# A change to a kernel

A Trainium2 kernel in raw Bass. Each change is traced through the code before it is run; then its result is given, and at the end why.

## The inputs

From the reference program:

~~~python
kernel_name = 'mk_prb_d1_jaxref_r2_887869'
_drawn_inputs = setup_inputs
def setup_inputs(seed: int=0):
    np.random.seed(seed)
    _w = jnp.asarray
    def _L0_attn_setup():
        import jax, jax.numpy as jnp
        import numpy as np
        HIDDEN = 1024
        NUM_HEADS = 16
        HEAD_DIM = HIDDEN // NUM_HEADS
        key = jax.random.key(seed)
        ks = jax.random.split(key, 5)
        B, S, H = (2, 1024, HIDDEN)
        qkv_bound = float(np.sqrt(6.0 / (H + 3 * H)))
        out_bound = float(np.sqrt(6.0 / (H + H)))
        return {'x': jax.random.normal(ks[0], (B, S, H), dtype=jnp.float32), 'W_qkv': jax.random.uniform(ks[1], (3 * H, H), minval=-qkv_bound, maxval=qkv_bound, dtype=jnp.float32), 'b_qkv': jnp.zeros((3 * H,), dtype=jnp.float32), 'W_out': jax.random.uniform(ks[2], (H, H), minval=-out_bound, maxval=out_bound, dtype=jnp.float32), 'b_out': jnp.zeros((H,), dtype=jnp.float32)}
    _L0_attn_in = _L0_attn_setup()
    def _L0_ffn_setup():
        import jax, jax.numpy as jnp
        import numpy as np
        FP8 = jnp.float8_e4m3fn
        key = jax.random.key(seed)
        k1, k2 = jax.random.split(key)
        input1 = jax.random.normal(k1, (2, 2048, 1024), dtype=jnp.float32)
        input2 = jax.random.normal(k2, (1024, 1024), dtype=jnp.float32)
        scale = jnp.array(0.5, dtype=jnp.float32)
        scale1 = jnp.array(0.5, dtype=jnp.float32)
        return {'input1': input1, 'input2': input2, 'scale': scale, 'scale1': scale1}
    _L0_ffn_in = _L0_ffn_setup()
    _d = {'L0_attn_x': _L0_attn_in['x'], 'L0_attn_W_qkv': _L0_attn_in['W_qkv'], 'L0_attn_b_qkv': _L0_attn_in['b_qkv'], 'L0_attn_W_out': _L0_attn_in['W_out'], 'L0_attn_b_out': _L0_attn_in['b_out'], 'L0_ffn_input2': _L0_ffn_in['input2'], 'L0_ffn_scale': _L0_ffn_in['scale'], 'L0_ffn_scale1': _L0_ffn_in['scale1']}
    _x0 = _d['L0_attn_x']
    _d['L0_attn_x'] = jax.random.normal(jax.random.fold_in(jax.random.key(seed), 1), (4, 1024, 1024), dtype=_x0.dtype)
    del _x0
    return _d
def setup_inputs(seed=0):
    import zlib
    import numpy as np
    out = dict(_drawn_inputs(seed))
    spreads = {'L0_attn_b_qkv': (0.0, 0.8), 'L0_attn_b_out': (0.0, 2.0)}
    factors = {'L0_attn_W_qkv': 8.0, 'L0_attn_W_out': 8.0}
    for name, (base, spread) in spreads.items():
        noise = np.random.default_rng([zlib.crc32(name.encode()), seed]).standard_normal(out[name].shape)
        drawn = base * np.exp(spread * noise) if base else spread * noise
        out[name] = jnp.asarray(drawn.astype(out[name].dtype))
    for name, factor in factors.items():
        out[name] = (out[name] * factor).astype(out[name].dtype)
    return out
~~~

## The kernel

This version passes the check below. Parts that the changes do not touch are left out, as marked.

~~~python
import concourse.bass as bass
from concourse import mybir
from contextlib import ExitStack
B, S, H = 4, 1024, 1024
HEADS, D = 16, 64
PAIRS = HEADS // 2
T = 128
NT = S // T
CH = 512
VW = 2 * D + 2
ST_UNITS = [
    [(0, 0, 512)],
    [(1, 128, 384), (3, 384, 128)],
    [(2, 256, 256), (6, 768, 256)],
    [(0, 512, 512)], [(1, 512, 512)], [(2, 512, 512)], [(3, 512, 512)],
    [(4, 512, 512)],
    [(5, 640, 384), (7, 896, 128)],
]
MAX_UNITS = [
    [(0, 0, 128), (2, 0, 384)],
    [(1, 0, 256), (5, 512, 256)],
    [(3, 0, 512)],
    [(4, 0, 512)],
    [(4, 512, 128), (6, 512, 384)],
    [(5, 0, 512)],
    [(6, 0, 512)],
    [(7, 0, 512)],
    [(7, 512, 512)],
]
NU = len(ST_UNITS)
SEGS = 4
def block_at(kb, qt):
    for u, parts in enumerate(ST_UNITS):
        off = 0
        for k, q0, w in parts:
            if k == kb and q0 <= qt * T < q0 + w:
                return u, off + qt * T - q0
            off += w
    raise ValueError((kb, qt))
def pair_steps(with_next, with_x):
    plan = []
    def spread(steps, start, every):
        plan.extend((start + i * every, step) for i, step in enumerate(steps))
    spread([("max", 1, u) for u in range(NU)], 2, 3)
    spread([("mt", 1, 0), ("mr", 1, 0)], 32, 5)
    spread([("st", 0, u) for u in range(NU)], 4, 4.5)
    spread([("pv", 0, 0), ("pv", 0, 1)], 22, 5)
    spread([("pv", 0, 2), ("pv", 0, 3)], 49, 4)
    spread([("st", 1, u) for u in range(NU)], 46, 4.4)
    spread([("pv", 1, 0), ("pv", 1, 1)], 68, 5)
    spread([("pv", 1, 2), ("pv", 1, 3)], 93, 4)
    spread([("ot", t, 0) for t in range(0, NT, 2)], 98, 0.5)
    if with_next:
        spread([("proj", n, s) for n in range(4) for s in range(SEGS)], 0, 3.6)
        spread([("max", 2, u) for u in range(NU)], 74, 2.3)
        spread([("mt", 2, 0), ("mr", 2, 0)], 96, 3)
    if with_x:
        x_at = 30 if with_next else 4
        spread([("xs", 0, 0), ("xn", 0, 0)], x_at, 8)
        spread([("xf", 0, 0), ("xf", 1, 0)], x_at + 20, 5)
        spread([("xm", 0, 0)], x_at + 28, 0)
        spread([("xb", 0, 0)], x_at + 64, 0)
    return [step for _, step in sorted(plan)]
def first_steps():
    out = [("ffn", t, half) for t in range(NT) for half in range(2)]
    v = [("v", t, half) for t in range(NT) for half in range(2)]
    out += v[:5] + [("proj", n, s) for n in range(4) for s in range(SEGS)]
    v = v[5:]
    mx = [("max", 2, u) for u in range(NU)] + [("mt", 2, 0)]
    out.append(v.pop(0))
    while v or mx:
        if v:
            out.append(v.pop(0))
        if mx:
            out.append(mx.pop(0))
    return out + [("mr", 2, 0)]
def is_unit(step):
    kind = step[0]
    return kind in ("max", "mt", "ot", "xf", "xb", "ffn", "v")
def has_hi(step):
    return is_unit(step) and step[0] not in ("max", "xb", "ffn")
def units(steps):
    return sum(map(is_unit, steps))
def his(steps):
    return sum(map(has_hi, steps))
W_ORDER = [24 + i for i in range(NT)] + [8 * g + p for p in range(PAIRS) for g in range(3)]
W_PRO, HI_PRO = 1 + 3 * NT + 2 * len(W_ORDER), 2 * NT + 2 * len(W_ORDER)
class Count:
    def __init__(self, f, out_units, with_x):
        self.first = f(first_steps())
        self.pair = f(pair_steps(True, with_x))
        self.last = f(pair_steps(False, with_x))
        self.at_out = self.first + (PAIRS - 1) * self.pair + self.last
        self.all = self.at_out + out_units
U = [Count(units, 2 * NT, x) for x in (False, True)]
HI = [Count(his, 0, x) for x in (False, True)]
assert U[0].pair % 3 == 0 and U[1].pair % 3 == 0 and U[1].all % 3 == 0
SHIFT = 32768.0
NEG = -1.0e30
def block_kernel(nc, x, w_qkv, b_qkv, w_out, b_out, w2, scale, scale1, out):
    fp32, f16, bf16 = mybir.dt.float32, mybir.dt.float16, mybir.dt.bfloat16
    u32 = mybir.dt.uint32
    ALU = mybir.AluOpType
    ACT = mybir.ActivationFunctionType
    AX = mybir.AxisListType
    w_d = nc.dram_tensor("w_split", (4 * NT, T, 2 * NT * T), f16, kind="Internal").ap()
    w2_d = nc.dram_tensor("w2_quantised", (NT, T, H), bf16, kind="Internal").ap()
    xs_d = nc.dram_tensor("x_split", (B * NT, T, 2 * NT * T), f16, kind="Internal").ap()
    xq_d = nc.dram_tensor("x_quantised", (B * NT, T, NT * T), bf16, kind="Internal").ap()
    y_d = nc.dram_tensor("ffn_part", (B * NT, T, H), fp32, kind="Internal").ap()
# ... lines 111 to 113 left out
    with ctx:
        def sem(name):
            return ctx.enter_context(nc.semaphore(name))
        def small(name, shape, dt):
            return ctx.enter_context(nc.sbuf_tensor(name, shape, dt))
        xs_r = small("xs_region", [T, 8192], fp32)
        v_r = small("v_region", [T, NT * HEADS * VW // 2], fp32)
        w_r = small("wqk_region", [T, 4096], fp32)
        s_r = small("stack_region", [T, 8192], fp32)
        p_r = small("p_region", [T, NU * CH], fp32)
        o_r = small("ot_region", [T, 8192], fp32)
        wo_r = small("wo_region", [T, 8192], fp32)
# ... lines 126 to 136 left out
        bias = small("biases", [T, 3, NT], fp32)
        sc = small("scalars", [T, 104], fp32)
        def tiles16(region, dt=f16):
            return region.bitcast(dt).rearrange("p (g l k f) -> p g l k f", l=2, k=NT, f=T)
        xs = tiles16(xs_r[:, :])
        WV = tiles16(o_r[:, :])
        WO = tiles16(wo_r[:, :])
        wqk = tiles16(w_r[:, :])
        V = v_r[:, :].bitcast(f16).rearrange("p (t h w) -> p t h w", t=NT, h=HEADS)
        w2q = w_r[:, :].bitcast(bf16).rearrange("p (k n) -> p k n", k=NT)
        P = p_r[:, :].bitcast(f16).rearrange("p (u l q) -> p u l q", u=NU, l=2)
        xq = p_r[:, 0:4096].bitcast(bf16).rearrange("p (t k f) -> p t k f", t=NT, k=NT)
        OT = o_r[:, :].bitcast(f16).rearrange("p (l g t) -> p l g t", l=2, g=PAIRS)
        stk = s_r[:, :].bitcast(f16).rearrange("p (r w t) -> p r w t", r=2, w=8)
        QA = [[stk[:, r, 2 * h, :] for h in range(2)] for r in range(2)]
        QB = [[stk[:, r, 2 * h + 1, :] for h in range(2)] for r in range(2)]
        KA = [[stk[:, r, 4 + h, :] for h in range(2)] for r in range(2)]
        KB = [[stk[:, r, 6 + h, :] for h in range(2)] for r in range(2)]
# ... lines 155 to 163 left out
        qk32 = [wo_r[:, 7168 + CH * i:7168 + CH * (i + 1)] for i in range(2)]
        raw = [reg[:, 1024 * i:1024 * i + 1024] for reg in (xs_r, v_r, s_r, o_r) for i in range(NT)]
        w2t, w2y, w2m, w2q32 = (w_r[:, 1024 * i:1024 * i + 1024] for i in range(4))
        w2b = w_r[:, 0:512].bitcast(bf16)
        wst = tiles16(p_r[:, 0:4096])
        col = {}
        def s_(name, n=1):
            if name not in col:
                col[name] = (sum(w for _, w in col.values()), n)
            a, w = col[name]
            return sc[:, a:a + w]
        WK = [ctx.enter_context(nc.psum_tensor(f"work{i}", [T, CH], fp32)) for i in range(3)]
        ST = [ctx.enter_context(nc.psum_tensor(f"scores{i}", [T, CH], fp32)) for i in range(3)]
        PV = ctx.enter_context(nc.psum_tensor("pv", [T, CH], fp32))
        PJ = ctx.enter_context(nc.psum_tensor("proj", [T, CH], fp32))
        work_full = sem("work_full")
        work_hi = sem("work_hi")
        work_free = sem("work_free")
# ... lines 182 to 188 left out
        pj_free = sem("pj_free")
# ... lines 190 to 193 left out
        stage_dma = [sem(f"stage_dma{i}") for i in range(2)]
# ... lines 195 to 203 left out
        wv_dma, wo_dma, w2q_dma = sem("wv_dma"), sem("wo_dma"), sem("w2q_dma")
        bout_dma = sem("bout_dma")
        raw_dma = [sem(f"raw_dma{i}") for i in range(NT)]
        misc_dma = sem("misc_dma")
        w2_dma = sem("w2_dma")
        w2_st = sem("w2_st")
        w_st = [sem(f"w_st{i}") for i in range(4)]
# ... lines 211 to 218 left out
        q_y, q_m, q_done = sem("q_y"), sem("q_m"), sem("q_done")
        w2_y, w2_m, w2_done = sem("w2_y"), sem("w2_m"), sem("w2_done")
# ... lines 221 to 223 left out
            def __init__(self, eng, s):
                self.eng, self.s, self.base, self.n = eng, s, 0, 0
            def step(self, ins):
                ins.then_inc(self.s, 1)
                self.n += 1
                self.eng.wait_ge(self.s, self.base + self.n)
        def until(eng, s, value):
            eng.wait_ge(s, value)
            eng.sem_inc(held, 1)
        def at(i):
            return slice(i, i + 1) if isinstance(i, int) else bass.ds(i, 1)
        def batches(eng, body):
            with eng.Fori(0, B - 1) as b:
                body(b, True)
            body(B - 1, False)
        def pairs(eng, body):
            with eng.Fori(0, PAIRS // 2 - 1) as j:
                for r in range(2):
                    body(2 * j + r, r, j, True, True)
            body(PAIRS - 2, 0, PAIRS // 2 - 1, True, False)
            body(PAIRS - 1, 1, PAIRS // 2 - 1, False, False)
        block = ctx.enter_context(nc.Block())
        @block.sync
        def _(sp):
# ... lines 248 to 250 left out
            def load_x(k, slot):
                sp.dma_start(xt[slot], x_t[k, :, :]).then_inc(x_dma[slot], 16)
            def store_x(k, free):
                until(sp, work_free, free)
                sp.dma_start(xs_d[k, :, :], wo_r[:, 5632:6656].bitcast(f16)).then_inc(xs_st, 16)
                sp.dma_start(xq_d[k, :, :], xqs).then_inc(xq_st, 16)
            load_x(0, 0)
            for t in range(NT):
                if t < NT - 1:
                    load_x(t + 1, (t + 1) % 2)
                if t == 0:
                    sp.dma_start(w2t, w2[0:T, :]).then_inc(w2_dma, 16)
                store_x(t, 3 + 1 + 3 * (t + 1))
            for i, w in enumerate(W_ORDER):
                if i % 4 == 3:
                    t = i // 4
                    sp.wait_ge(w2_done, t + 1)
                    sp.dma_start(w2_d[t, :, :], w2b).then_inc(w2_st, 16)
                    if t < NT - 1:
                        sp.wait_ge(w2_st, 16 * (t + 1))
                        sp.dma_start(w2t, w2[(t + 1) * T:(t + 2) * T, :]).then_inc(w2_dma, 16)
                sp.wait_ge(work_free, 3 + 1 + 3 * NT + 2 * (i + 1))
                sp.dma_start(w_d[w, :, :], p_r[:, 1024 * (i % 4):1024 * (i % 4) + 1024].bitcast(f16))\
                  .then_inc(w_st[i % 4], 16)
            sp.wait_ge(w2_st, 16 * NT)
            for q in w_st:
                sp.wait_ge(q, 16 * len(W_ORDER) // 4)
            def load_batch(b):
                until(sp, xs_st, (b + 1) * NT * 16)
                until(sp, xq_st, (b + 1) * NT * 16)
                sp.dma_start(xs_r[:, :].bitcast(f16).rearrange("p (t n) -> p t n", t=NT),
                             xs_d[bass.ds(b * NT, NT), :, :].rearrange("t p n -> p t n")).then_inc(xs_dma, 16)
            def load_quantised(b):
                sp.dma_start(p_r[:, 0:4096].bitcast(bf16).rearrange("p (t n) -> p t n", t=NT),
                             xq_d[bass.ds(b * NT, NT), :, :].rearrange("t p n -> p t n")).then_inc(xq_dma, 16)
                sp.dma_start(w2q, w2_d.rearrange("k p n -> p k n")).then_inc(w2q_dma, 16)
                sp.dma_start(bout, b_out.rearrange("(a n) -> a n", a=1).to_broadcast((T, H)))\
                  .then_inc(bout_dma, 16)
                for t in range(2):
                    sp.dma_start(xr[t], x_t[b * NT + t, :, :]).then_inc(xr_dma[t], 16)
            def load_pair(p, slot):
                for i in range(2):
                    sp.dma_start(w_r[:, 2048 * slot + 1024 * i:2048 * slot + 1024 * i + 1024].bitcast(f16),
                                 w_d[p + NT * i, :, :]).then_inc(w_dma[slot], 16)
            def stacks(n, r, gp):
                s, c = n % 2, slice((n % 2) * CH, (n % 2) * CH + CH)
                until(sp, pj_lo, 2 + gp * 4 + n + 1)
                for h in range(2):
                    rows = slice(D * h, D * h + D)
                    hi, lo = stage[rows, s, 0, :], stage[rows, s, 1, :]
                    if n < 2:
                        todo = [(stk[0:D, r, 2 * h:2 * h + 2, c], stage[rows, s, :, :]), (QA[r][h][D:T, c], hi)]
                    else:
                        todo = [(stk[0:D, r, 4 + h:8:2, c], stage[rows, s, 0:1, :].to_broadcast((D, 2, CH))),
                                (KA[r][h][D:T, c], lo)]
                    for dst, src in todo:
                        sp.dma_start(dst, src).then_inc(stage_dma[s], 16)
            sp.wait_ge(work_full, W_PRO)
            load_batch(0)
            load_quantised(0)
            def batch(b, with_x):
                n = U[with_x]
                base = b * U[1].all + W_PRO
                until(sp, work_full, base)
                sp.dma_start(o_r[:, :].bitcast(f16).rearrange("p (g n) -> p g n", g=NT),
                             w_d[2 * NT:3 * NT, :, :].rearrange("g p n -> p g n")).then_inc(wv_dma, 16)
                if with_x:
                    load_x((b + 1) * NT, 0)
                u = 0
                for step in first_steps():
                    kind, a, c = step
                    u += is_unit(step)
                    if kind == "ffn":
                        until(sp, work_free, base + 3 + u)
                        sp.dma_start(y_d[b * NT + a, :, c * CH:(c + 1) * CH], yst[c]).then_inc(y_st[c], 16)
                        if c == 1 and a + 2 < NT:
                            sp.dma_start(xr[a % 2], x_t[b * NT + a + 2, :, :]).then_inc(xr_dma[a % 2], 16)
                        if a == NT - 1 and c == 1:
                            load_pair(0, 0)
                            load_pair(1, 1)
                    elif kind == "proj" and c == SEGS - 1:
# ... lines 332 to 334 left out
                def pair(p, r, turn, with_next, more):
# ... lines 336 to 342 left out
                    for step in pair_steps(with_next, with_x):
# ... lines 344 to 348 left out
                        elif kind == "xb":
                            store_x((b + 1) * NT + p, k)
                            if not with_next:
                                load_batch(b + 1)
                                load_w_out()
                    if not with_next and not with_x:
                        load_w_out()
                def load_w_out():
                    sp.dma_start(wo_r[:, :].bitcast(f16).rearrange("p (g n) -> p g n", g=NT),
                                 w_d[3 * NT:4 * NT, :, :].rearrange("g p n -> p g n")).then_inc(wo_dma, 16)
                pairs(sp, pair)
                until(sp, st_full, 1 + (b + 1) * PAIRS * 2 * NU)
                for t in range(2):
                    sp.dma_start(yt[t], y_d[b * NT + t, :, :]).then_inc(y_dma[t], 16)
                if with_x:
                    until(sp, pv_full, 4 + (b + 1) * PAIRS * 8)
                    load_quantised(b + 1)
                for t in range(NT):
                    until(sp, work_free, base + 3 + n.at_out + 2 * (t + 1))
                    sp.dma_start(out_t[b * NT + t, :, :], yt[t % 2]).then_inc(out_st[t % 2], 16)
                    if t + 2 < NT:
# ... lines 370 to 375 left out
        def _(pe):
# ... lines 377 to 380 left out
            def x_rows(g, slot, bank, k):
                pe.wait_ge(xn_ready, k + 1)
                for i in range(4):
                    ins = pe.transpose(bank[:, i * T:(i + 1) * T],
                                       xt[slot][:, (4 * g + i) * T:(4 * g + i + 1) * T], ident[:, :])
                ins.then_inc(work_full, 1)
            def x_quantised(bank, k):
                pe.wait_ge(q_done, k + 1)
                tb = bank[:, :].bitcast(bf16)
                for i in range(NT):
                    ins = pe.transpose(tb[:, i * T:(i + 1) * T], xqt[:, i * T:(i + 1) * T], identb[:, :])
                ins.then_inc(work_full, 1)
# ... lines 393 to 409 left out
            def split_product(bank, n, stationary, moving, lo=0, hi=None):
                for k in range(lo, n if hi is None else hi):
                    for i, (a, b) in enumerate(((0, 0), (0, 1), (1, 0))):
                        ins = pe.matmul(bank[:, :], stationary(a, k), moving(b, k),
                                        start=(k == 0 and i == 0), stop=(k == n - 1 and i == 2))
                return ins
            def batch(b, with_x):
                nu = U[with_x]
                base = b * U[1].all + W_PRO
                def proj(n, seg, s, gp):
                    kind, c = n // 2, n % 2
                    if seg == 0:
                        pe.wait_ge(pj_free, gp * 4 + n + 1)
                    ins = split_product(PJ, NT, lambda l, k: wqk[:, 2 * s + kind, l, k, :],
                                        lambda l, k: xs[:, 4 * c:4 * c + 4, l, k, :],
                                        seg * NT // SEGS, (seg + 1) * NT // SEGS)
                    if seg == SEGS - 1:
                        ins.then_inc(pj_full, 1)
                def maxima(h, u, r, bank, free):
                    pe.wait_ge(work_free, free)
                    off = 0
                    for qt, k, w in MAX_UNITS[u]:
                        ins = pe.matmul(bank[:, off:off + w], QA[r][h][:, qt * T:(qt + 1) * T],
                                        KA[r][h][:, k:k + w], start=True, stop=True)
                        if k <= qt * T < k + w:
                            d = off + qt * T - k
                            ins = pe.matmul(bank[:, d:d + T], identb[:, :], maskb[:, :],
                                            start=False, stop=True, skip_group_check=True)
                        off += w
                    ins.then_inc(work_full, 1)
                def max_transpose(h, bank, free, ready):
                    pe.wait_ge(work_free, free)
                    pe.wait_ge(m_ready, ready)
                    pe.transpose(bank[0:NT, 0:T], m_neg[:, h, :], ident[:, :]).then_inc(work_full, 1)
                u = 0
                for step in first_steps():
# ... lines 446 to 448 left out
                    if kind == "ffn":
# ... lines 450 to 453 left out
                        for k in range(NT):
                            ins = pe.matmul(bank[:, :], xq[:, a, k, :], w2q[:, k, c * CH:(c + 1) * CH],
                                            start=(k == 0), stop=(k == NT - 1))
                        ins.then_inc(work_full, 1)
                    elif kind == "v":
                        if a == 0 and c == 0:
                            pe.wait_ge(wv_dma, (b + 1) * 16)
                            pe.wait_ge(xs_dma, (b + 1) * 16)
                        pe.wait_ge(work_free, free)
                        split_product(bank, NT, lambda l, k: xs[:, a, l, k, :],
                                      lambda l, k: WV[:, 4 * c:4 * c + 4, l, k, :]).then_inc(work_full, 1)
                    elif kind == "proj":
                        if a == 0 and c == 0:
                            pe.wait_ge(w_dma[0], b * PAIRS * 16 + 32)
                        proj(a, c, 0, b * PAIRS)
                    elif kind == "max":
                        if c == 0:
                            for s in range(2):
                                pe.wait_ge(stage_dma[s], 64 + (b * PAIRS + 1) * 128)
                        maxima(0, c, 0, bank, free)
                    elif kind == "mt":
                        max_transpose(0, bank, free, b * HEADS + 1)
                    u += is_unit(step)
                def pair(p, r, turn, with_next, more):
                    gp = b * PAIRS + p
                    u = 0
                    for step in pair_steps(with_next, with_x):
# ... lines 481 to 518 left out
                        elif kind == "proj":
                            if a == 0 and c == 0:
                                pe.wait_ge(w_dma[1 - r], (b * (PAIRS // 2) + turn + r + 1) * 32)
                            proj(a, c, 1 - r, gp + 1)
                        elif kind == "max":
                            if a == 2 and c == 0:
                                for s in range(2):
                                    pe.wait_ge(stage_dma[s], 64 + (gp + 2) * 128)
                            maxima(a % 2, c, r if a == 1 else 1 - r, bank, free)
                        elif kind == "mt":
                            max_transpose(a % 2, bank, free, gp * 2 + a + 1)
                        elif kind == "xf":
                            pe.wait_ge(work_free, free)
                            x_rows(a, r, bank, (b + 1) * NT + p)
                        elif kind == "xb":
# ... lines 534 to 545 left out
                for t in range(NT):
                    for half in range(2):
                        u = nu.at_out + 2 * t + half
                        pe.wait_ge(work_free, base + u + 1)
                        split_product(WK[(W_PRO + u) % 3], PAIRS,
                                      lambda l, k: OT[:, l, k, t * T:(t + 1) * T],
                                      lambda l, k: WO[:, 4 * half:4 * half + 4, l, k, :]).then_inc(work_full, 1)
            batches(pe, batch)
        @block.scalar
        def _(act):
            for i in range(NT):
                for g, src in enumerate((w_qkv[0:H, :], w_qkv[H:2 * H, :], w_qkv[2 * H:3 * H, :], w_out)):
                    act.dma_start(raw[NT * g + i], src[i * T:(i + 1) * T, :]).then_inc(raw_dma[i], 16)
            def x_scaled(k, slot):
                act.wait_ge(xn_ready, k + 1)
                if not (isinstance(k, int) and k == 0):
                    act.wait_ge(q_done, k)
                act.activation(qy, xt[slot], ACT.Copy, scale=s_("scale_x")).then_inc(q_y, 1)
            def x_hi(k, g, bank, full):
                act.wait_ge(work_full, full)
                if g == 0 and not (isinstance(k, int) and k == 0):
                    act.wait_ge(xs_st, k * 16)
                act.activation(xst[:, 0, 4 * g:4 * g + 4, :], bank[:, :].rearrange("p (k f) -> p k f", k=4),
                               ACT.Copy).then_inc(work_hi, 1)
# ... lines 570 to 575 left out
            act.wait_ge(sc_ready, 2)
            for i, w in enumerate(W_ORDER):
                m = w // NT
                if i % 4 == 0:
                    t = i // 4
                    act.wait_ge(w2_dma, 16 * (t + 1))
                    act.activation(w2y, w2t, ACT.Copy, scale=s_("scale1")).then_inc(w2_y, 1)
                for g in range(2):
                    n = 1 + 3 * NT + 2 * i + g
                    act.wait_ge(work_full, n + 1)
                    if i >= 4:
                        act.wait_ge(w_st[i % 4], 16 * (i // 4))
                    act.activation(wst[:, i % 4, 0, 4 * g:4 * g + 4, :],
                                   WK[n % 3][:, :].rearrange("p (k f) -> p k f", k=4), ACT.Copy,
                                   scale=s_("w_s", 4)[:, m:m + 1]).then_inc(work_hi, 1)
            def rows_to_stack(h, r, k):
                until(act, work_free, k)
                for part in range(2):
                    act.dma_start(QB[r][h][D + part:D + part + 1, :], m_hl[:, h, part, :]).then_inc(m_dma[h], 16)
# ... lines 595 to 597 left out
                def proj(n, gp):
                    s = n % 2
                    until(act, stage_dma[s], 64 + gp * 128 + (n // 2) * 64)
                    act.wait_ge(pj_free, 1 + gp * 4 + n + 1)
                    act.activation(stage[:, s, 0, :], qk32[s], ACT.Copy).then_inc(pj_hi, 1)
                def max_rows(h, full, bank, gp):
                    act.wait_ge(work_full, full)
                    act.wait_ge(m_dma[h], 32 + gp * 32)
                    act.activation(m_hl[:, h, 0, :], bank[0:NT, 0:T], ACT.Copy, scale=1.0 / SHIFT)\
                       .then_inc(work_hi, 1)
# ... lines 608 to 666 left out
        def _(v):
            me = Chain(v, dve)
            def rounding(y, m, done):
                me.step(v.tensor_scalar(m.bitcast(u32), y.bitcast(u32), 0x7F800000, None, ALU.bitwise_and))
                v.tensor_scalar(m, m, 2.0 ** -6, 1.5 * 2.0 ** 20, ALU.max, ALU.mult).then_inc(done, 1)
            X_CHAIN = 4
            def x_statistics(k, turn, slot):
                a, stats = xt[slot], s_("stats", 12)
                v.wait_ge(x_dma[slot], 16 * (turn + 1))
                v.bn_stats(stats[:, 0:6], a[:, 0:CH])
                me.step(v.bn_stats(stats[:, 6:12], a[:, CH:H]))
                v.sem_inc(held, 1)
                me.step(v.bn_aggr(s_("mv", 2), stats))
                v.tensor_scalar(s_("var"), s_("mv", 2)[:, 1:2], 1e-5, None, ALU.add).then_inc(var_ready, 1)
            def x_normalised(k, slot):
                v.wait_ge(rstd_ready, k + 1)
                me.step(v.tensor_scalar(s_("rs10"), s_("rstd"), 2.0 ** 10, None, ALU.mult))
                v.tensor_scalar(xt[slot], xt[slot], s_("mv", 2)[:, 0:1], s_("rs10"), ALU.subtract, ALU.mult)\
                 .then_inc(xn_ready, 1)
            def x_rounding(k):
                v.wait_ge(q_y, k + 1)
                rounding(qy, qm, q_m)
            def x_lo(g, bank, hi_n):
                v.wait_ge(work_hi, hi_n)
                hi, lo = (xst[:, l, 4 * g:4 * g + 4, :] for l in range(2))
                v.tensor_tensor(lo, bank[:, :].rearrange("p (k f) -> p k f", k=4), hi, ALU.subtract)\
                 .then_inc(work_free, 1)
            def x_quantised(k, bank, full):
                v.wait_ge(work_full, full)
                if not (isinstance(k, int) and k == 0):
                    v.wait_ge(xq_st, k * 16)
                v.tensor_copy(xqs, bank[:, :].bitcast(bf16)).then_inc(work_free, 1)
# ... lines 699 to 717 left out
            rmx = s_("rmx", 4 * NT)
            def raw_maxima(t, g):
                if g == 0:
                    v.wait_ge(raw_dma[t], 64)
                return v.tensor_reduce(rmx[:, NT * g + t:NT * g + t + 1], raw[NT * g + t], AX.X, ALU.max,
                                       apply_absolute_value=True)
            for t in range(NT):
                x_statistics(t, t // 2, t % 2)
                if t >= 1:
                    raw_maxima(t - 1, 0)
                x_normalised(t, t % 2)
                if t >= 1:
                    n = 1 + 3 * (t - 1) + 2
                    x_quantised(t - 1, WK[n % 3], n + 1)
                    raw_maxima(t - 1, 1)
                x_rounding(t)
                for g in range(2):
                    n = 1 + 3 * t + g
# ... lines 736 to 753 left out
            def power(dst, src, e):
                return v.tensor_scalar(dst.bitcast(u32), src.bitcast(u32), -1.0, float((254 + e) << 23),
                                       ALU.mult, ALU.add)
# ... lines 757 to 770 left out
            me.step(v.reciprocal(e2, s_("scale1")))
            v.tensor_tensor(s_("c_f"), e1, e2, ALU.mult).then_inc(sc_ready, 1)
            for i, w in enumerate(W_ORDER):
                m = w // NT
                if i % 4 == 0:
                    v.wait_ge(w2_y, i // 4 + 1)
                    rounding(w2y, w2m, w2_m)
                for g2 in range(2):
                    n = 1 + 3 * NT + 2 * i + g2
# ... lines 780 to 789 left out
            def batch(b, with_x):
# ... lines 791 to 793 left out
                def proj(n, gp, p):
                    v.wait_ge(pj_full, gp * 4 + n + 1)
                    v.wait_ge(pj_lo, gp * 4 + n + 1)
                    v.tensor_scalar(qk32[n % 2], PJ[:, :], s_("c_q") if n < 2 else s_("c_k"),
                                    bias[:, n // 2, at(p)], ALU.mult, ALU.add).then_inc(pj_free, 1)
                def maxima(h, u, bank, full):
                    v.wait_ge(work_full, full)
                    off = 0
                    for qt, k, w in MAX_UNITS[u]:
                        ins = v.tensor_reduce(m_part[:, h, qt, k // CH:k // CH + 1],
                                              bank[:, off:off + w], AX.X, ALU.max)
                        off += w
                    ins.then_inc(work_free, 1)
                    if u == NU - 1:
                        v.wait_ge(work_free, full + 3)
                        v.tensor_reduce(m_neg[:, h, :], m_part[:, h, :, :], AX.X, ALU.max,
                                        negate=True).then_inc(m_ready, 1)
                def max_rows(h, bank, hi_n):
                    v.wait_ge(work_hi, hi_n)
                    v.scalar_tensor_tensor(out=m_hl[:, h, 1, :], in0=bank[0:NT, 0:T],
                                           scalar=1.0 / SHIFT, in1=m_hl[:, h, 0, :],
                                           op0=ALU.mult, op1=ALU.subtract).then_inc(work_free, 1)
# ... lines 816 to 899 left out
        def _(g):
# ... lines 901 to 913 left out
            Q_CHAIN = 3
            def quantise(k, ready, done, y, m, q, dst):
                g.wait_ge(ready, k + 1)
                me.step(g.tensor_tensor(y, y, m, ALU.add))
                me.step(g.tensor_tensor(q, y, m, ALU.subtract))
                g.sem_inc(held, 1)
                me.step(g.tensor_scalar(y, q, 2.0 ** 119 * 1.125, 0.0, ALU.mult, ALU.mult))
                g.tensor_tensor(dst, q, y, ALU.add).then_inc(done, 1)
            def x_rstd(k):
                g.wait_ge(var_ready, k + 1)
                g.tensor_tensor(s_("rstd"), s_("var"), s_("half"), ALU.pow).then_inc(rstd_ready, 1)
            x_rstd(0)
            for t in range(NT):
                if t >= 1:
                    g.wait_ge(work_full, 1 + 3 * t)
                quantise(t, q_m, q_done, qy, qm, qq, xqt)
                if t + 1 < NT:
                    x_rstd(t + 1)
            g.wait_ge(mx_ready, 1)
            g.partition_all_reduce(s_("g", 7), s_("mx", 7), T, bass.bass_isa.ReduceOp.max).then_inc(gmax, 1)
            for t in range(NT):
                quantise(t, w2_m, w2_done, w2y, w2m, w2q32, w2b)
            chain0 = me.n
            def batch(b, with_x):
                nu = U[with_x]
                base = b * U[1].all + W_PRO
                g.wait_ge(bout_dma, (b + 1) * 16)
                for t in range(NT):
                    g.wait_ge(xr_dma[t % 2], b * 64 + 16 * (t // 2 + 1))
                    g.tensor_tensor(xr[t % 2], xr[t % 2], bout, ALU.add).then_inc(xb_ready, 1)
                def proj(n, gp):
                    g.wait_ge(pj_hi, gp * 4 + n + 1)
                    g.tensor_tensor(stage[:, n % 2, 1, :], qk32[n % 2], stage[:, n % 2, 0, :],
                                    ALU.subtract).then_inc(pj_lo, 1)
                for kind, a, c in first_steps():
                    if kind == "proj" and c == SEGS - 1:
                        proj(a, b * PAIRS)
                def pair(p, r, turn, with_next, more):
                    gp = b * PAIRS + p
                    me.base, me.n = chain0 + (b * NT + p) * Q_CHAIN, 0
                    for kind, a, c in pair_steps(with_next, with_x):
                        if kind == "proj" and c == SEGS - 1:
                            proj(a, gp + 1)
                        if kind == "pv":
                            n = a * 4 + c
                            g.wait_ge(pv_free, 1 + gp * 8 + n + 1)
                            if n == 0:
                                g.wait_ge(work_full, base + nu.first + p * nu.pair)
                            dst = ost[:, 2 * c:2 * c + 2, a * D:(a + 1) * D]
                            g.tensor_tensor(dst, pv_num[:, n % 2, :, :],
                                            pv_rec[:, n % 2, :, :].to_broadcast((T, 2, D)),
                                            ALU.mult).then_inc(o_done, 1)
                        elif kind == "xs":
                            x_rstd((b + 1) * NT + p)
                        elif kind == "xm":
                            g.wait_ge(work_full, base + nu.first + p * nu.pair)
                            quantise((b + 1) * NT + p, q_m, q_done, qy, qm, qq, xqt)
                pairs(g, pair)
            batches(g, batch)
_INS = ['L0_attn_x', 'L0_attn_W_qkv', 'L0_attn_b_qkv', 'L0_attn_W_out', 'L0_attn_b_out',
        'L0_ffn_input2', 'L0_ffn_scale', 'L0_ffn_scale1']
_OUTS = [((B, S, H), 'float32')]
def kernel(**inputs):
# ... lines 977 to 982 left out
    for name in _INS:
# ... lines 984 to 987 left out
        args.append(nc.dram_tensor(f"in_{name}_dram", a.shape, _mybir.dt.from_np(a.dtype), kind="ExternalInput").ap())
    for i, (shape, dtype) in enumerate(_OUTS):
        dt = _mybir.dt.from_np(_np.dtype(dtype))
        args.append(nc.dram_tensor(f"out_{i}_dram", shape, dt, kind="ExternalOutput").ap())
# ... lines 992 to 996 left out
~~~

## The check

Each version is built for the chip and then run in the instruction-level simulator with its race detector on. The run must end, and the outputs must be finite and agree with the reference within bounds. A version can fail by a data race, a semaphore race, a deadlock, NaN or inf, wrong values, a read of memory that it has not written, or a refusal by the build. The simulator fills memory that was never written with NaN and refuses most reads of bytes that still belong to an earlier tile.

## Change 1, to the kernel above

~~~diff
--- before.py
+++ after.py
@@ -18,15 +18,17 @@
 ]
 MAX_UNITS = [
     [(0, 0, 128), (2, 0, 384)],
-    [(1, 0, 256), (5, 512, 256)],
     [(3, 0, 512)],
     [(4, 0, 512)],
-    [(4, 512, 128), (6, 512, 384)],
     [(5, 0, 512)],
     [(6, 0, 512)],
     [(7, 0, 512)],
+    [(1, 0, 256), (5, 512, 256)],
+    [(4, 512, 128), (6, 512, 384)],
     [(7, 512, 512)],
 ]
+PROJ_UNITS = [(1, 0), (0, 0), (0, 1), (1, 1)]
+MAX_NEEDS = {0: [(0, 64), (1, 64)], 2: [(0, 128)], 6: [(1, 128)]}
 NU = len(ST_UNITS)
 SEGS = 4
 def block_at(kb, qt):
@@ -43,23 +45,24 @@
         plan.extend((start + i * every, step) for i, step in enumerate(steps))
     spread([("max", 1, u) for u in range(NU)], 2, 3)
     spread([("mt", 1, 0), ("mr", 1, 0)], 32, 5)
-    spread([("st", 0, u) for u in range(NU)], 4, 4.5)
+    spread([("st", 0, u) for u in range(NU)], 5, 4.4)
     spread([("pv", 0, 0), ("pv", 0, 1)], 22, 5)
-    spread([("pv", 0, 2), ("pv", 0, 3)], 49, 4)
-    spread([("st", 1, u) for u in range(NU)], 46, 4.4)
-    spread([("pv", 1, 0), ("pv", 1, 1)], 68, 5)
-    spread([("pv", 1, 2), ("pv", 1, 3)], 93, 4)
-    spread([("ot", t, 0) for t in range(0, NT, 2)], 98, 0.5)
+    spread([("pv", 0, 2), ("pv", 0, 3)], 50, 5)
+    spread([("st", 1, u) for u in range(NU)], 47, 4.4)
+    spread([("pv", 1, 0), ("pv", 1, 1)], 71, 6)
+    spread([("pv", 1, 2), ("pv", 1, 3)], 94, 3)
+    spread([("ot", t, 0) for t in range(0, NT, 2)], 98, 0.7)
     if with_next:
-        spread([("proj", n, s) for n in range(4) for s in range(SEGS)], 0, 3.6)
-        spread([("max", 2, u) for u in range(NU)], 74, 2.3)
-        spread([("mt", 2, 0), ("mr", 2, 0)], 96, 3)
+        spread([("proj", n, s) for n in range(4) for s in range(SEGS)], 0, 4.2)
+        spread([("max", 2, u) for u in range(6)], 66, 2.8)
+        spread([("max", 2, u) for u in range(6, NU)], 84, 2.5)
+        spread([("mt", 2, 0), ("mr", 2, 0)], 95, 3)
     if with_x:
         x_at = 30 if with_next else 4
         spread([("xs", 0, 0), ("xn", 0, 0)], x_at, 8)
         spread([("xf", 0, 0), ("xf", 1, 0)], x_at + 20, 5)
-        spread([("xm", 0, 0)], x_at + 28, 0)
-        spread([("xb", 0, 0)], x_at + 64, 0)
+        spread([("xm", 0, 0)], x_at + (32 if with_next else 16), 0)
+        spread([("xb", 0, 0)], x_at + (64 if with_next else 40), 0)
     return [step for _, step in sorted(plan)]
 def first_steps():
     out = [("ffn", t, half) for t in range(NT) for half in range(2)]
@@ -83,7 +86,8 @@
     return sum(map(is_unit, steps))
 def his(steps):
     return sum(map(has_hi, steps))
-W_ORDER = [24 + i for i in range(NT)] + [8 * g + p for p in range(PAIRS) for g in range(3)]
+W_ORDER = [NT * m + i for m in (0, 2, 3, 1) for i in range(NT)]
+W2_EVERY = 3
 W_PRO, HI_PRO = 1 + 3 * NT + 2 * len(W_ORDER), 2 * NT + 2 * len(W_ORDER)
 class Count:
     def __init__(self, f, out_units, with_x):
@@ -164,8 +168,8 @@
         qk32 = [wo_r[:, 7168 + CH * i:7168 + CH * (i + 1)] for i in range(2)]
         raw = [reg[:, 1024 * i:1024 * i + 1024] for reg in (xs_r, v_r, s_r, o_r) for i in range(NT)]
         w2t, w2y, w2m, w2q32 = (w_r[:, 1024 * i:1024 * i + 1024] for i in range(4))
-        w2b = w_r[:, 0:512].bitcast(bf16)
-        wst = tiles16(p_r[:, 0:4096])
+        w2b = p_r[:, 4096:4608].bitcast(bf16)
+        wst = tiles16(wo_r[:, 0:4096])
         col = {}
         def s_(name, n=1):
             if name not in col:
@@ -254,27 +258,22 @@
                 until(sp, work_free, free)
                 sp.dma_start(xs_d[k, :, :], wo_r[:, 5632:6656].bitcast(f16)).then_inc(xs_st, 16)
                 sp.dma_start(xq_d[k, :, :], xqs).then_inc(xq_st, 16)
+            def load_raw(i):
+                for g, src in enumerate((w_qkv[0:H, :], w_qkv[H:2 * H, :], w_qkv[2 * H:3 * H, :], w_out)):
+                    sp.dma_start(raw[NT * g + i], src[i * T:(i + 1) * T, :]).then_inc(raw_dma[i], 16)
             load_x(0, 0)
+            load_x(1, 1)
+            load_raw(0)
+            load_raw(1)
             for t in range(NT):
-                if t < NT - 1:
-                    load_x(t + 1, (t + 1) % 2)
                 if t == 0:
                     sp.dma_start(w2t, w2[0:T, :]).then_inc(w2_dma, 16)
+                if t + 2 < NT:
+                    sp.wait_ge(work_full, 1 + 3 * t + 2)
+                    sp.wait_ge(q_y, t + 1)
+                    load_x(t + 2, t % 2)
+                    load_raw(t + 2)
                 store_x(t, 3 + 1 + 3 * (t + 1))
-            for i, w in enumerate(W_ORDER):
-                if i % 4 == 3:
-                    t = i // 4
-                    sp.wait_ge(w2_done, t + 1)
-                    sp.dma_start(w2_d[t, :, :], w2b).then_inc(w2_st, 16)
-                    if t < NT - 1:
-                        sp.wait_ge(w2_st, 16 * (t + 1))
-                        sp.dma_start(w2t, w2[(t + 1) * T:(t + 2) * T, :]).then_inc(w2_dma, 16)
-                sp.wait_ge(work_free, 3 + 1 + 3 * NT + 2 * (i + 1))
-                sp.dma_start(w_d[w, :, :], p_r[:, 1024 * (i % 4):1024 * (i % 4) + 1024].bitcast(f16))\
-                  .then_inc(w_st[i % 4], 16)
-            sp.wait_ge(w2_st, 16 * NT)
-            for q in w_st:
-                sp.wait_ge(q, 16 * len(W_ORDER) // 4)
             def load_batch(b):
                 until(sp, xs_st, (b + 1) * NT * 16)
                 until(sp, xq_st, (b + 1) * NT * 16)
@@ -283,9 +282,12 @@
             def load_quantised(b):
                 sp.dma_start(p_r[:, 0:4096].bitcast(bf16).rearrange("p (t n) -> p t n", t=NT),
                              xq_d[bass.ds(b * NT, NT), :, :].rearrange("t p n -> p t n")).then_inc(xq_dma, 16)
+            def load_w2():
                 sp.dma_start(w2q, w2_d.rearrange("k p n -> p k n")).then_inc(w2q_dma, 16)
+            def load_b_out():
                 sp.dma_start(bout, b_out.rearrange("(a n) -> a n", a=1).to_broadcast((T, H)))\
                   .then_inc(bout_dma, 16)
+            def load_xr(b):
                 for t in range(2):
                     sp.dma_start(xr[t], x_t[b * NT + t, :, :]).then_inc(xr_dma[t], 16)
             def load_pair(p, slot):
@@ -293,27 +295,46 @@
                     sp.dma_start(w_r[:, 2048 * slot + 1024 * i:2048 * slot + 1024 * i + 1024].bitcast(f16),
                                  w_d[p + NT * i, :, :]).then_inc(w_dma[slot], 16)
             def stacks(n, r, gp):
-                s, c = n % 2, slice((n % 2) * CH, (n % 2) * CH + CH)
+                kind, half = PROJ_UNITS[n]
+                s, c = n % 2, slice(half * CH, half * CH + CH)
                 until(sp, pj_lo, 2 + gp * 4 + n + 1)
                 for h in range(2):
                     rows = slice(D * h, D * h + D)
                     hi, lo = stage[rows, s, 0, :], stage[rows, s, 1, :]
-                    if n < 2:
+                    if kind == 0:
                         todo = [(stk[0:D, r, 2 * h:2 * h + 2, c], stage[rows, s, :, :]), (QA[r][h][D:T, c], hi)]
                     else:
                         todo = [(stk[0:D, r, 4 + h:8:2, c], stage[rows, s, 0:1, :].to_broadcast((D, 2, CH))),
                                 (KA[r][h][D:T, c], lo)]
                     for dst, src in todo:
                         sp.dma_start(dst, src).then_inc(stage_dma[s], 16)
-            sp.wait_ge(work_full, W_PRO)
-            load_batch(0)
-            load_quantised(0)
+            for i, w in enumerate(W_ORDER):
+                if i % W2_EVERY == W2_EVERY - 1 and i // W2_EVERY < NT:
+                    t = i // W2_EVERY
+                    if t < NT - 1:
+                        sp.wait_ge(w2_y, t + 1)
+                        sp.dma_start(w2t, w2[(t + 1) * T:(t + 2) * T, :]).then_inc(w2_dma, 16)
+                    sp.wait_ge(w2_done, t + 1)
+                    sp.dma_start(w2_d[t, :, :], w2b).then_inc(w2_st, 16)
+                sp.wait_ge(work_free, 3 + 1 + 3 * NT + 2 * (i + 1))
+                sp.dma_start(w_d[w, :, :], wo_r[:, 1024 * (i % 4):1024 * (i % 4) + 1024].bitcast(f16))\
+                  .then_inc(w_st[i % 4], 16)
+                if i == NT - 1:
+                    load_batch(0)
+                    load_quantised(0)
+                if i == 2 * NT - 1:
+                    load_b_out()
+                    load_xr(0)
+                if i == W2_EVERY * NT:
+                    sp.wait_ge(w2_st, 16 * NT)
+                    load_w2()
+            for q in w_st:
+                sp.wait_ge(q, 16 * len(W_ORDER) // 4)
             def batch(b, with_x):
                 n = U[with_x]
                 base = b * U[1].all + W_PRO
                 until(sp, work_full, base)
-                sp.dma_start(o_r[:, :].bitcast(f16).rearrange("p (g n) -> p g n", g=NT),
-                             w_d[2 * NT:3 * NT, :, :].rearrange("g p n -> p g n")).then_inc(wv_dma, 16)
+                wv_rows = o_r[:, :].bitcast(f16).rearrange("p (g n) -> p g n", g=NT)
                 if with_x:
                     load_x((b + 1) * NT, 0)
                 u = 0
@@ -325,6 +346,10 @@
                         sp.dma_start(y_d[b * NT + a, :, c * CH:(c + 1) * CH], yst[c]).then_inc(y_st[c], 16)
                         if c == 1 and a + 2 < NT:
                             sp.dma_start(xr[a % 2], x_t[b * NT + a + 2, :, :]).then_inc(xr_dma[a % 2], 16)
+                        if c == 1 and a < NT // 2:
+                            sp.dma_start(wv_rows[:, 2 * a:2 * a + 2, :],
+                                         w_d[2 * NT + 2 * a:2 * NT + 2 * a + 2, :, :].rearrange("g p n -> p g n"))\
+                              .then_inc(wv_dma, 16)
                         if a == NT - 1 and c == 1:
                             load_pair(0, 0)
                             load_pair(1, 1)
@@ -349,8 +374,8 @@
                         elif kind == "xb":
                             store_x((b + 1) * NT + p, k)
                             if not with_next:
+                                load_w_out()
                                 load_batch(b + 1)
-                                load_w_out()
                     if not with_next and not with_x:
                         load_w_out()
                 def load_w_out():
@@ -363,6 +388,9 @@
                 if with_x:
                     until(sp, pv_full, 4 + (b + 1) * PAIRS * 8)
                     load_quantised(b + 1)
+                    load_w2()
+                    load_b_out()
+                    load_xr(b + 1)
                 for t in range(NT):
                     until(sp, work_free, base + 3 + n.at_out + 2 * (t + 1))
                     sp.dma_start(out_t[b * NT + t, :, :], yt[t % 2]).then_inc(out_st[t % 2], 16)
@@ -417,7 +445,7 @@
                 nu = U[with_x]
                 base = b * U[1].all + W_PRO
                 def proj(n, seg, s, gp):
-                    kind, c = n // 2, n % 2
+                    kind, c = PROJ_UNITS[n]
                     if seg == 0:
                         pe.wait_ge(pj_free, gp * 4 + n + 1)
                     ins = split_product(PJ, NT, lambda l, k: wqk[:, 2 * s + kind, l, k, :],
@@ -457,7 +485,7 @@
                         ins.then_inc(work_full, 1)
                     elif kind == "v":
                         if a == 0 and c == 0:
-                            pe.wait_ge(wv_dma, (b + 1) * 16)
+                            pe.wait_ge(wv_dma, (b + 1) * 64)
                             pe.wait_ge(xs_dma, (b + 1) * 16)
                         pe.wait_ge(work_free, free)
                         split_product(bank, NT, lambda l, k: xs[:, a, l, k, :],
@@ -467,9 +495,8 @@
                             pe.wait_ge(w_dma[0], b * PAIRS * 16 + 32)
                         proj(a, c, 0, b * PAIRS)
                     elif kind == "max":
-                        if c == 0:
-                            for s in range(2):
-                                pe.wait_ge(stage_dma[s], 64 + (b * PAIRS + 1) * 128)
+                        for s, count in MAX_NEEDS.get(c, []):
+                            pe.wait_ge(stage_dma[s], 64 + b * PAIRS * 128 + count)
                         maxima(0, c, 0, bank, free)
                     elif kind == "mt":
                         max_transpose(0, bank, free, b * HEADS + 1)
@@ -521,9 +548,9 @@
                                 pe.wait_ge(w_dma[1 - r], (b * (PAIRS // 2) + turn + r + 1) * 32)
                             proj(a, c, 1 - r, gp + 1)
                         elif kind == "max":
-                            if a == 2 and c == 0:
-                                for s in range(2):
-                                    pe.wait_ge(stage_dma[s], 64 + (gp + 2) * 128)
+                            if a == 2:
+                                for s, count in MAX_NEEDS.get(c, []):
+                                    pe.wait_ge(stage_dma[s], 64 + (gp + 1) * 128 + count)
                             maxima(a % 2, c, r if a == 1 else 1 - r, bank, free)
                         elif kind == "mt":
                             max_transpose(a % 2, bank, free, gp * 2 + a + 1)
@@ -553,9 +580,6 @@
             batches(pe, batch)
         @block.scalar
         def _(act):
-            for i in range(NT):
-                for g, src in enumerate((w_qkv[0:H, :], w_qkv[H:2 * H, :], w_qkv[2 * H:3 * H, :], w_out)):
-                    act.dma_start(raw[NT * g + i], src[i * T:(i + 1) * T, :]).then_inc(raw_dma[i], 16)
             def x_scaled(k, slot):
                 act.wait_ge(xn_ready, k + 1)
                 if not (isinstance(k, int) and k == 0):
@@ -576,9 +600,11 @@
             act.wait_ge(sc_ready, 2)
             for i, w in enumerate(W_ORDER):
                 m = w // NT
-                if i % 4 == 0:
-                    t = i // 4
+                if i % W2_EVERY == 0 and i // W2_EVERY < NT:
+                    t = i // W2_EVERY
                     act.wait_ge(w2_dma, 16 * (t + 1))
+                    if t >= 1:
+                        act.wait_ge(w2_done, t)
                     act.activation(w2y, w2t, ACT.Copy, scale=s_("scale1")).then_inc(w2_y, 1)
                 for g in range(2):
                     n = 1 + 3 * NT + 2 * i + g
@@ -721,14 +747,15 @@
                     v.wait_ge(raw_dma[t], 64)
                 return v.tensor_reduce(rmx[:, NT * g + t:NT * g + t + 1], raw[NT * g + t], AX.X, ALU.max,
                                        apply_absolute_value=True)
+            x_statistics(0, 0, 0)
             for t in range(NT):
-                x_statistics(t, t // 2, t % 2)
-                if t >= 1:
-                    raw_maxima(t - 1, 0)
                 x_normalised(t, t % 2)
+                if t + 1 < NT:
+                    x_statistics(t + 1, (t + 1) // 2, (t + 1) % 2)
                 if t >= 1:
                     n = 1 + 3 * (t - 1) + 2
                     x_quantised(t - 1, WK[n % 3], n + 1)
+                    raw_maxima(t - 1, 0)
                     raw_maxima(t - 1, 1)
                 x_rounding(t)
                 for g in range(2):
@@ -772,8 +799,8 @@
             v.tensor_tensor(s_("c_f"), e1, e2, ALU.mult).then_inc(sc_ready, 1)
             for i, w in enumerate(W_ORDER):
                 m = w // NT
-                if i % 4 == 0:
-                    v.wait_ge(w2_y, i // 4 + 1)
+                if i % W2_EVERY == 1 and i // W2_EVERY < NT:
+                    v.wait_ge(w2_y, i // W2_EVERY + 1)
                     rounding(w2y, w2m, w2_m)
                 for g2 in range(2):
                     n = 1 + 3 * NT + 2 * i + g2
@@ -794,8 +821,9 @@
                 def proj(n, gp, p):
                     v.wait_ge(pj_full, gp * 4 + n + 1)
                     v.wait_ge(pj_lo, gp * 4 + n + 1)
-                    v.tensor_scalar(qk32[n % 2], PJ[:, :], s_("c_q") if n < 2 else s_("c_k"),
-                                    bias[:, n // 2, at(p)], ALU.mult, ALU.add).then_inc(pj_free, 1)
+                    kind = PROJ_UNITS[n][0]
+                    v.tensor_scalar(qk32[n % 2], PJ[:, :], s_(("c_q", "c_k")[kind]),
+                                    bias[:, kind, at(p)], ALU.mult, ALU.add).then_inc(pj_free, 1)
                 def maxima(h, u, bank, full):
                     v.wait_ge(work_full, full)
                     off = 0
@@ -924,14 +952,16 @@
                 g.tensor_tensor(s_("rstd"), s_("var"), s_("half"), ALU.pow).then_inc(rstd_ready, 1)
             x_rstd(0)
             for t in range(NT):
+                if t + 1 < NT:
+                    x_rstd(t + 1)
                 if t >= 1:
                     g.wait_ge(work_full, 1 + 3 * t)
                 quantise(t, q_m, q_done, qy, qm, qq, xqt)
-                if t + 1 < NT:
-                    x_rstd(t + 1)
             g.wait_ge(mx_ready, 1)
             g.partition_all_reduce(s_("g", 7), s_("mx", 7), T, bass.bass_isa.ReduceOp.max).then_inc(gmax, 1)
             for t in range(NT):
+                if t >= 1:
+                    g.wait_ge(w2_st, 16 * t)
                 quantise(t, w2_m, w2_done, w2y, w2m, w2q32, w2b)
             chain0 = me.n
             def batch(b, with_x):
~~~

### Trace

1. The hunks, in order.
- `MAX_UNITS` is reordered, and `PROJ_UNITS` and `MAX_NEEDS` are new.
- `pair_steps` has new times; `xm` and `xb` get separate offsets for the last pair.
- `W_ORDER` runs m = 0, 2, 3, 1; `W2_EVERY` is 3.
- `w2b` moves to `p_r[:, 4096:4608]`, `wst` to `wo_r[:, 0:4096]`.
- On SP: raw loads move there from ACT; `load_x` runs two ahead; the weight loop issues `load_batch(0)`, `load_quantised(0)`, `load_b_out`, `load_xr` and `load_w2` early; Wv comes in four loads; `load_w_out` and `load_batch(b + 1)` swap places.
- On PE: `proj` takes (kind, half) from the table; `wv_dma` count is 64; `stage_dma` waits are split.
- On ACT, DVE and Pool: the w2 cadence, earlier statistics and `x_rstd`, `w2_done` and `w2_st` waits, bias by kind.

2. Do the new unit tables agree? n=0 is K half 0 (s=0), n=1 Q half 0 (s=1), n=2 Q half 1 (s=0), n=3 K half 1 (s=1). Each unit posts 2 heads × 2 DMAs × 16 = 64. Max units 0 and 1 use qt 0, 2, 3 and K below 512: counts 64 and 64 cover them. Units 2 to 5 use qt 4..7 with K half 0: s0 at 128 adds Q half 1. Units 6 to 8 need K half 1: s1 at 128. Can n=2's increments meet the 64 wait early? ACT runs `until(act, stage_dma[s], 64 + gp * 128 + (n // 2) * 64)` before refilling stage s, so n=0's four copies have landed before n=2's are issued. There are still nine units, ending in (7,512,512), so `u == NU - 1` holds.

3. Schedule. With a next pair, projections end at 15 × 4.2 = 63, max 2 runs from 66 to 89, `mt` is at 95 and `mr` at 98. Without one, `xm` falls at 20 and `xf` at 24 and 29, where the old code had `xm` at 32. Does `xm` need `xf`? Pool's `quantise` waits for `q_m`, and rounding waits for `q_y`. The place where `x_scaled` and `x_rounding` are emitted inside `pair` is left out, so this stays undecided. Unit counts are unchanged, so bank rotation holds.

4. Prologue x loop. At t=0 SP waits for `work_full` 3 and `q_y` 1, then loads x 2 into slot 0. Both readers of slot 0, the transposes of units 1 and 2 and the ACT scaling, are then done. At a middle trip t=3 the waits are 12 and 4; at t=5, the last reload, 18 and 6. Does early `x_statistics(t + 1)` damage `mv`, `var` or `rstd`? DVE has passed `rstd_ready` t+1, so Pool has read `var`. `rs10` is completed by `me.step` before `var_ready` is raised again, so Pool overwrites `rstd` afterwards. `mv` is rewritten by `bn_aggr` only after the wait in `me.step` on the second `bn_stats`, a later DVE instruction than its reader.

5. Is there a cycle? Pool's `x_rstd(t+1)` needs statistics t+1, which need x t+1. That load waits on scaling and transposes of t-1, which need quantise t-2, already earlier on Pool. SP's intervening store of t-2 needs DVE's copy in its iteration t-1, also earlier. No cycle appears in the printed waits.

6. Weight loop. `wst` slot i%4 is rewritten only after `w_st[i % 4]` reaches `16 * (i // 4)`. The first write follows `sc_ready`, hence `gmax`, hence all x quantising on Pool. w2: ACT produces chunk 0 at i=0, DVE rounds it at i=1, SP stores it at i=2. Chunk 1 is at i=3, 4, 5; chunk 7 at 21, 22, 23. `w2y` reuse is held by `act.wait_ge(w2_done, t)`, `w2t` by `w2_y`, `w2b` by Pool's `w2_st` 16t. `load_w2` at i=24 waits for `w2_st` 128, so `w_r` is free.

7. Early region loads. `load_batch(0)` at i=7 follows `work_free` for the last m=0 transpose, so the raw rows in `xs_r` are finished. `xq` goes to columns 0..4095 of `p_r`, and `w2b` occupies 4096..4607, exactly to the region's 4608 columns. The homes of `bout` and `xr` are left out; the load at i=15 follows the m=2 rows of `s_r`. `o_r` is finished at i=23, before Wv is loaded into it. The four Wv loads add 64 a batch and PE waits for `(b + 1) * 64`, the full total.

8. The swap in the `xb` branch of the last pair. The new order is
`store_x((b + 1) * NT + p, k)`, then `load_w_out()`, then `load_batch(b + 1)`.
`store_x` waits for `work_free`, then issues `sp.dma_start(xs_d[k, :, :], wo_r[:, 5632:6656].bitcast(f16))` with `xs_st` += 16, and the `xqs` store. `load_w_out` issues `sp.dma_start(wo_r[:, :]..., w_d[3 * NT:4 * NT, ...])`, which writes all 8192 columns, 5632..6655 among them.

9. Does anything make the load wait for the store's read? Take b=0, p=7: k=15, and the store brings `xs_st` to 256 when it lands. In the old order `load_batch(1)` came between and held SP at `until(sp, xs_st, (b + 1) * NT * 16)`, called with b+1, so 2 × 8 × 16 = 256, and likewise at `xq_st`. Those waits now follow the `wo_r` load. `load_w_out`'s printed body has no wait of its own, and the branch has none between the calls.

10. Could the shared SP queue order them? The Trainium skill's page on DMA says nothing orders DMAs across the 16 engines, and that the ordering available is the completion semaphore. Within one engine's queue it promises only that earlier reads are finished when a later descriptor completes. The store reads 128 partition rows of `wo_r`, and the load is a different pattern split over the same engines, so nothing printed guarantees that each row's read precedes the overwrite.

11. Other users of `wo_r` there: the wait in `store_x` proves the transposes and copies done, so the bytes are valid when the stores are issued; only the reads of `store_x`'s two stores against the load's write are open. This occurs at the end of batches 0, 1 and 2. If the load won, Wout bytes would enter `xs_d` and spoil the next batch, but the unordered access comes first.

12. Weighing. The tables, x prologue and w2 pipeline close on printed waits; the earlier `xm` is open because its lines are left out. The swapped `load_w_out` is an unordered write over bytes that an outstanding DMA reads, on every schedule. The forecast is a data race on `wo_r` at the end of batch 0.

Verdict before the run: it fails with a data race (chance of passing: 6 in 100).

### Result

The version passed the check.

## Why change 1 passed

A near version deadlocked:

~~~text
DeadlockException: Deadlock detected!
simulate(): machine quiescent with 10 timeline(s) still parked — deadlock:
  Core 0: DVE waits for SP, SP waits for DVE.
  The program has branches, so an instruction said to be still to come may never run.
  Core 0: DVE is stuck at I-10855 (BNStats, kernel.py:701): x_dma0 (Sem121) is 16 and must be >= 32. SP I-74 (DMACopy, kernel.py:256) would add 16, but comes 3 instructions after I-71, where SP is stuck; 4 more instructions would add to it.
[cut]
~~~

From that version to this one:

~~~diff
--- before.py
+++ after.py
@@ -267,10 +267,11 @@
             load_raw(1)
             for t in range(NT):
-                if 1 <= t < NT - 1:
-                    load_x(t + 1, (t + 1) % 2)
-                if t + 2 < NT:
-                    load_raw(t + 2)
                 if t == 0:
                     sp.dma_start(w2t, w2[0:T, :]).then_inc(w2_dma, 16)
+                if t + 2 < NT:
+                    sp.wait_ge(work_full, 1 + 3 * t + 2)
+                    sp.wait_ge(q_y, t + 1)
+                    load_x(t + 2, t % 2)
+                    load_raw(t + 2)
                 store_x(t, 3 + 1 + 3 * (t + 1))
             def load_batch(b):
~~~

The easiest place to break is the x prologue. In DVE's loop, `x_statistics(t + 1, ...)` now stands before `x_quantised(t - 1, ...)`. At t=1 DVE needs x 2 in slot 0 before it frees the bank that SP's `store_x(0, ...)` waits for.

The near version issued `load_x(t + 1, ...)` from t=1, after `store_x(0, ...)`. Its message shows the cycle: `x_dma0` is 16 and must be 32, while the DMA that would add 16, I-74, comes after I-71, where SP is stuck. I-71 is likely the `work_free` wait of that store; the message does not name it.

Here `load_x(t + 2, t % 2)` precedes `store_x(t, ...)`, so x 2 no longer depends on the first store. That removes the old cover for slot reuse, so two waits replace it: `work_full` at `1 + 3 * t + 2` (3 at t=0) covers both transpose units, and `q_y` at `t + 1` covers ACT's scaling. This follows from code and message.

The feared pair, `store_x` then `load_w_out`, drew no report. The Trainium skill on DMA puts both 128-partition transfers on 16 engines split by partition, and says that when a later descriptor in one engine's queue completes, an earlier one has finished reading. That likely explains the clean run; the detector's rule is not printed.

The trace in hindsight. Step 10 went wrong in its reason. It said the load "is a different pattern split over the same engines" and assumed that one partition's read and overwrite could fall on different engines. The printed shapes speak against that: `xs_d[k, :, :]` and `p g n` are both led by 128 partitions, both DMAs are issued by `sp`, and the Trainium skill says HWDGE splits such a 128-partition transfer by partition.

The hazard is therefore most likely a write after a read on one engine's queue, not a read of data still being written. The skill's completion rule favours earlier reads: within one ring, a later packet's write comes after an earlier packet's read.

Step 9's facts hold: 256 is right, and the `xs_st` wait does now come after the load. Step 12 then raised "nothing printed guarantees" to a race on every schedule, which the code did not support. Steps 4 and 5 treated the real prologue risk correctly, and their counts 3, 12 and 18 recount. The passing version keeps the swapped order; its safety on a chip is not settled by this run.

To carry over. When statistics are prefetched ahead of the work that frees a store, check that the load feeding them is issued before that store's wait and has its own waits for the slot's readers. Before calling two DMAs of one issuing engine a race, separate overwrite-after-read from read-after-write and work out from the shapes which SDMA engine serves each partition.
